# A change to a kernel

A Trainium2 kernel in raw Bass. Each change is traced through the code before it is run; then its result is given, and at the end why.

## The inputs

The reference program's inputs, by name, type and shape:

~~~text
x: float32 [12500, 64]
src: int32 [412500]
dst: int32 [412500]
edge_attr_4: float32 [412500, 4]
L0_gnn_weight: float32 [64, 64]
L1_gnn_Wm1: float32 [132, 64]
L1_gnn_bm1: float32 [64]
L1_gnn_gm1: float32 [64]
L1_gnn_betm1: float32 [64]
L1_gnn_Wm2: float32 [64, 64]
L1_gnn_bm2: float32 [64]
L1_gnn_gm2: float32 [64]
L1_gnn_betm2: float32 [64]
L1_gnn_Wu1: float32 [128, 64]
L1_gnn_bu1: float32 [64]
L1_gnn_gu1: float32 [64]
L1_gnn_betu1: float32 [64]
L1_gnn_Wu2: float32 [64, 64]
L1_gnn_bu2: float32 [64]
L1_gnn_gu2: float32 [64]
L1_gnn_betu2: float32 [64]
~~~

## The kernel

This version passes the check below. Parts that the changes do not touch are left out, as marked.

~~~python
from contextlib import ExitStack
import numpy as np
import concourse.bass as bass
from concourse import mybir
F32 = mybir.dt.float32
BF16 = mybir.dt.bfloat16
I32 = mybir.dt.int32
U16 = mybir.dt.uint16
ALU = mybir.AluOpType
ACT = mybir.ActivationFunctionType
AX = mybir.AxisListType.X
ds = bass.ds
P = 128
N, D, E = 12500, 64, 412500
NCH = -(-N // P)
NC = NCH + 1
NFAKE = NCH * P
NROW = NC * P
# ... lines 19 to 24 left out
REC = 8
TB = 16
NPAIRS = (E + NCH * (2 * P - 1 + 7)) // (2 * P) + 1
NBLK = -(-2 * NPAIRS // TB)
NBLK += NBLK % 2
NT = NBLK * TB
# ... lines 31 to 33 left out
ROW = 68
INVLAM, SQ, LAM, REAL = D, D + 1, D + 2, D + 3
NIT = 7
CPI = NCH // NIT
AGW = D + 1
EPS = 1e-5
BIG = 28900
# ... lines 41 to 43 left out
def build(nc, x, src, dst, attr, w0t, wm1, bm1, gm1, betm1, wm2, bm2, gm2, betm2,
          wu1, bu1, gu1, betu1, wu2, bu2, gu2, betu2, out):
    ctx = ExitStack()
    dram = lambda name, shape, dt: nc.dram_tensor(name, shape, dt, kind="Internal").ap()
    rec_d = dram("rec_d", ((NBLK + 2) * P * TB, REC), F32)
    ids_d = dram("ids_d", (TCOL * P,), I32)
    h0_d = dram("h0_d", (NROW, ROW), F32)
    rows_d = dram("rows_d", (NBLK + 2, P, TB * ROW), F32)
    slots_d = dram("slots_d", (NBLK, TB * P), BF16)
    b_d = dram("b_d", (NROW, D), F32)
# ... lines 54 to 57 left out
    with ctx:
# ... lines 59 to 61 left out
        def sem(name):
            s = nc.alloc_semaphore(name)
            phase_sems.append(s)
            return s
        def end_phase():
            nc.all_engine_barrier()
            nc.clear_and_free_semaphores(phase_sems)
            nc.all_engine_barrier()
            phase_sems.clear()
        X = sb("X", [P, NCH, D])
        HA = sb("HA", [P, NC * (D + AGW)])
        HB = HA[:, 0:NC * D]
        AG = HA[:, NC * D:NC * (D + AGW)]
# ... lines 75 to 78 left out
        ident = sb("ident", [P, P])
# ... lines 80 to 85 left out
        big = sb("big", [P, BIG])
        H3 = HB[:, 0:NCH * D].rearrange("p (c d) -> p c d", d=D)
        s_i, d_i = big[:, 0:COLS].bitcast(I32), big[:, COLS:2 * COLS].bitcast(I32)
        top = [0]
        def take(words, dt=F32):
            a = big[:, top[0]:top[0] + words]
            top[0] += words
            assert top[0] <= BIG, top[0]
            return a if dt == F32 else a.bitcast(dt)
        ps = ctx.enter_context(nc.psum_tensor("ps", [P, 4096], F32))
        passed = {e: nc.alloc_semaphore(f"passed_{e}") for e in ("v", "a", "p", "t", "s")}
        def hold(eng, who, s, value):
            eng.wait_ge(s, value)
            eng.sem_inc(passed[who], 1)
        def chain(eng, s, loop=False):
            k = [0]
            def link(ins):
                k[0] += 1
                ins.then_inc(s, 1)
                eng.wait_ge(s, k[0])
            def done():
                eng.wait_ge(s, k[0])
                eng.sem_inc(s, -k[0])
            return (link, done) if loop else (link, k)
# ... lines 110 to 120 left out
        with nc.Block() as block:
# ... lines 122 to 141 left out
            def _(v):
                v.memset(X[:, :, :], 0.0).then_inc(s_c, 1)
                v.memset(s_i[:, LASTE:COLS], NFAKE).then_inc(s_c, 1)
                v.memset(d_i[:, LASTE:COLS], N).then_inc(s_c, 1)
                v.wait_ge(s_p, 10)
                v.tensor_copy(iota_f[:, :], iota_i[:, :]).then_inc(s_c, 1)
                v.tensor_copy(iota_b[:, :], iota_i[:, :]).then_inc(s_c, 1)
                v.tensor_copy(ident_b[:, :], ident[:, :]).then_inc(s_c, 1)
                v.wait_ge(s_ip, 1)
                v.tensor_copy(iota_p[:, :], iota_pi[:, :]).then_inc(s_c, 1)
            @block.sync
            def _(sp):
                sp.wait_ge(s_c, 1)
                full = (NCH - 1) * P
                sp.dma_start(X[:, 0:NCH - 1, :], x[0:full, :].rearrange("(c p) d -> p c d", p=P)).then_inc(s_ld, 16)
                sp.dma_start(X[0:N - full, NCH - 1, :], x[full:N, :]).then_inc(s_ld, 16)
                sp.wait_ge(s_ld, 32)
# ... lines 159 to 188 left out
        end_phase()
        top[0] = 0
        top[0] = 2 * COLS
# ... lines 192 to 204 stand in the diff
        ta, tt, tv = [0], [0], [0]
        with nc.Block() as block:
            @block.sync
            def _(sp):
# ... lines 209 to 211 left out
                sp.wait_ge(s_w, 1)
                for h in range(2):
                    sp.dma_start(wblk[h * D:(h + 1) * D, h * D:(h + 1) * D], w0t).then_inc(s_st, 16)
                sp.wait_ge(s_v, 82)
                sp.dma_start(h0_d.rearrange("(c p) w -> p c w", p=P), ROWS).then_inc(s_st, 16)
# ... lines 217 to 219 left out
            def _(v):
                link, k = chain(v, s_v)
                v.memset(wblk, 0.0).then_inc(s_w, 1)
                link(v.memset(ROWS, 0.0))
                layernorm(v, link, XN, VA, TMP)
                v.wait_ge(s_a, 1)
                layernorm_end(v, link, VA, RT, T1)
                assert k[0] == 14
# ... lines 228 to 237 stand in the diff
                link(v.tensor_scalar(T2, T2, 1e-30, None, ALU.max))
                v.wait_ge(s_a, 3)
                refine(v, link, XN, T1, RC)
# ... lines 241 to 243 left out
                artanh_finish(v, link, RT, LP, LM, SE, T1, T2, AT)
                assert k[0] == 44, k
# ... lines 246 to 264 left out
                link(v.tensor_tensor(T1, T1, AT, ALU.mult))
                link(v.reciprocal(T2, T1))
                link(v.tensor_scalar(RC, padrow[:, :], -1.0, 1.0, ALU.mult, ALU.add))
                link(v.tensor_tensor(ROWS[:, 0:NCH, LAM], T1, RC, ALU.mult))
                link(v.tensor_tensor(ROWS[:, 0:NCH, INVLAM], T2, RC, ALU.mult))
                link(v.tensor_copy(ROWS[:, 0:NCH, REAL], RC))
                assert k[0] == 82, k
            @block.scalar
# ... lines 273 to 281 stand in the diff
                a.wait_ge(s_v, 29)
                a.activation(LP, RT, ACT.Ln, bias=1.0).then_inc(s_a, 1)
                a.activation(LM, RT, ACT.Ln, bias=1.0, scale=-1.0).then_inc(s_a, 1)
                a.wait_ge(s_v, 47)
                a.activation(T1, RC, ACT.Tanh).then_inc(s_a, 1)
                a.wait_ge(s_v, 55)
                a.activation(HN, T1, ACT.Sqrt).then_inc(s_a, 1)
                a.wait_ge(s_v, 60)
                a.activation(LP, RT, ACT.Ln, bias=1.0).then_inc(s_a, 1)
                a.activation(LM, RT, ACT.Ln, bias=1.0, scale=-1.0).then_inc(s_a, 1)
# ... lines 292 to 307 stand in the diff
        PC = HA[:, COLS + COLS // 2:3 * COLS].bitcast(BF16).rearrange("p (j c) -> p j c", c=3)
        J = 26
        NS = COLS // J
        L = 8
        NW = 4
        GJ = J // 2
        CH = 15
# ... lines 315 to 338 left out
        earlier = take(GJ * GJ // 2 + 1, BF16)[:, 0:GJ * GJ]
# ... lines 340 to 342 left out
        stage = [take(NW * L * REC) for _ in range(2)]
# ... lines 344 to 365 left out
        NHI, NLO = 13, 8
        assert NHI * NLO >= NC and COLS % NLO == 0
        PW = 496
# ... lines 369 to 371 left out
        LO = [big[:, late_at + COLS // 2 + b * (NLO * PW // 2):late_at + COLS // 2 + (b + 1) * (NLO * PW // 2)].bitcast(BF16)
              for b in range(2)]
        assert late_at + COLS // 2 + NLO * PW <= late_end
        HI = [HA[:, 3 * COLS // 2 + b * (NHI * PW // 2):3 * COLS // 2 + (b + 1) * (NHI * PW // 2)].bitcast(BF16) for b in range(2)]
# ... lines 376 to 390 left out
        Y = [ps[:, 1024 + b * 512:1024 + b * 512 + NW * CH * L] for b in range(2)]
# ... lines 392 to 395 left out
        s_v, s_cntd, s_mm, s_pool, s_ld, s_bl, s_clr, s_blank, h_rdy, h_used, s_hist, s_cast = (
            sem(f"so_{k}") for k in ("v", "cntd", "mm", "pool", "ld", "bl", "clr", "blank", "hrdy", "hused", "hist", "cast"))
# ... lines 398 to 407 left out
        with nc.Block() as block:
# ... lines 409 to 682 left out
            def _(a):
# ... lines 684 to 692 left out
                def segments(b):
                    consume(a, seg_rdy)
                    consume(a, da_free[b])
                    for n in range(ACTD):
                        j = J - ACTD + n
                        a.activation(DH[b][:, j * WS:(j + 1) * WS], iota_w, ACT.Square, scale=-1.0,
                                     bias=seg_f[b][:, j:j + 1]).then_inc(s_sq, 1)
                    for n in range(ACTD):
# ... lines 701 to 703 left out
                        last = a.activation(o, o, ACT.Relu, scale=-1.0, bias=1.0)
# ... lines 705 to 753 left out
        def piece3(v, link, src, tmp, table):
            link(v.tensor_copy(table[:, :, 0, :], src))
            link(v.tensor_tensor(tmp, src, table[:, :, 0, :], ALU.subtract))
            link(v.tensor_copy(table[:, :, 1, :], tmp))
            link(v.tensor_tensor(tmp, tmp, table[:, :, 1, :], ALU.subtract))
            link(v.tensor_copy(table[:, :, 2, :], tmp))
        OTP = ps[:, 0:1024].bitcast(BF16)
# ... lines 761 to 778 left out
        def load_records(sp, q, extra=()):
# ... lines 780 to 805 left out
        def onehots(v, q, b, i):
            hold(v, "v", q.rec_in[b], i * 16 + 16)
            hold(v, "v", q.ot_used[b], i + 1)
            for t in range(TB):
                last = v.tensor_scalar(q.O[b][:, t * P:(t + 1) * P], iota_b[:, :], q.rec[b][:, t * REC:t * REC + 1],
                                       None, ALU.is_equal)
            last.then_inc(q.oh[b], 1)
# ... lines 813 to 821 left out
        def copy_onehots(a, q, k):
            hold(a, "a", q.ot_done, k + 1)
            hold(a, "a", q.xs_done, k + 1)
            for n in range(2):
                last = a.activation(q.OT[:, n * 1024:(n + 1) * 1024], OTP[:, n * 1024:(n + 1) * 1024], ACT.Copy)
            last.then_inc(q.ot_cp, 1)
# ... lines 828 to 841 left out
        end_phase()
        top[0] = 0
        TW = 3 * D + 4
        T0 = take(NC * TW // 2, BF16)
        T0w = T0.rearrange("p (c w) -> p c w", w=TW)
# ... lines 847 to 869 stand in the diff
        XY, X2A = HA[:, 0:NT], HA[:, NT:2 * NT]
        R2 = HA[:, 0:NT]
        QT = TB // 4
        G = [take(TB * ROW) for _ in range(4)]
        G3 = [g.rearrange("p (t w) -> p t w", w=ROW) for g in G]
# ... lines 875 to 878 left out
        SB = [HA[:, 2 * NT + (b + 1) * 1024:2 * NT + (b + 2) * 1024].bitcast(BF16) for b in range(2)]
        OT = [take(TB * P // 2, BF16) for _ in range(2)]
# ... lines 881 to 890 left out
        s_oh, ot_rdy, s_e, slot_st = (sem(f"l0_{k}") for k in ("oh", "ot", "e", "slotst"))
        PARTS = (0, 16, 32, 44, NBLK // 4)
# ... lines 893 to 898 stand in the diff
            k1 = PARTS[q + 1] * 4 if q < 3 else NBLK
            c = slice(PARTS[q] * 4 * TB, k1 * TB)
            return c, c.stop - c.start
        def each_block(eng, body, part=None):
            for q in range(4):
                with eng.Fori(PARTS[q], PARTS[q + 1]) as i:
# ... lines 905 to 931 left out
        with nc.Block() as block:
            @block.sync
# ... lines 934 to 939 stand in the diff
                    b = g % 2
                    consume(sp, slot_rdy[g])
# ... lines 942 to 945 left out
                    sp.dma_start(SB[b], slots_d[ds(k, 1), :].to_broadcast([P, TB * P])).then_inc(sb_in[b], 16)
# ... lines 947 to 971 left out
            def _(a):
                def indices(g):
                    consume(a, rec_in[g], 16)
                    a.activation(idx[g % 2], rec3[g][:, :, 1], ACT.Copy).then_inc(idx_rdy[g % 2], 1)
                    a.activation(slot[g], rec3[g][:, :, 0], ACT.Copy).then_inc(slot_rdy[g], 1)
# ... lines 977 to 984 left out
                def part_functions(q):
# ... lines 986 to 989 left out
                    a.activation(W1[:, 0:n], R2[:, c], ACT.Ln, bias=1.0).then_inc(s_logs, 1)
                    a.activation(W2[:, 0:n], R2[:, c], ACT.Ln, bias=1.0, scale=-1.0).then_inc(s_logs, 1)
# ... lines 992 to 995 left out
            def _(t):
                for h in range(2):
                    t.sem_inc(xs_free[h], 1)
                def step(g, i, k, last=False, end=False):
                    consume(t, ot_rdy)
                    chunks = chunks_of(t, k * (TB // 2))
                    for q in range(4):
                        consume(t, xs_free[q % 2])
                        for n in range(QT):
                            o = q * QT + n
# ... lines 1006 to 1014 stand in the diff
                    consume(v, s_oh)
                    v.sem_inc(ot_rdy, 1)
                    v.sem_inc(sb_free[b], 1)
                def step(g, i, k, last=False, end=False):
                    if not last:
# ... lines 1020 to 1029 left out
                    v.tensor_copy(EDG3[:, ds(k * TB, TB), :], G3[g][:, :, SQ:SQ + 3]).then_inc(s_e, 1)
# ... lines 1031 to 1036 left out
                def part_weights(q):
                    c, n = part_columns(q)
                    w1, w2, w3, w4, r = W1[:, 0:n], W2[:, 0:n], W3[:, 0:n], W4[:, 0:n], R2[:, c]
                    link, done = chain(v, s_n, loop=True)
# ... lines 1041 to 1056 left out
        top[0] = 0
        W1, W2 = take(NT), take(NT)
        top[0] = mark0
        LAMA = EDG3[:, :, 1]
        ssq, pn, lp, lm, se, t1, t2, at_ = [take(1) for _ in range(8)]
        s_v, s_a, s_t = sem("w_v"), sem("w_a"), sem("w_t")
# ... lines 1063 to 1084 left out
            def _(a):
                a.activation(W2, R2, ACT.Square, accum_out=ssq).then_inc(s_a, 1)
                a.wait_ge(s_v, 1)
                a.activation(pn, ssq, ACT.Sqrt).then_inc(s_a, 1)
                a.wait_ge(s_v, 7)
                a.activation(lp, ssq, ACT.Ln, bias=1.0).then_inc(s_a, 1)
                a.activation(lm, ssq, ACT.Ln, bias=1.0, scale=-1.0).then_inc(s_a, 1)
                a.wait_ge(s_v, 27)
                a.activation(R2, R2, ACT.Exp, scale=-1.0).then_inc(s_a, 1)
            @block.tensor
            def _(t):
                t.wait_ge(s_a, 1)
                t.matmul(ps[:, 0:1], ones[:, :], ssq, start=True, stop=True).then_inc(s_t, 1)
# ... lines 1098 to 1106 left out
        def add_sums(v, q, b, i, k, width, stride, base):
            chunks = chunks_of(v, k * (TB // 2))
            for n in range(TB // 2):
# ... lines 1110 to 1114 left out
                c0 = base + n // (TB // 4) * 512 + n % (TB // 4) * stride
# ... lines 1116 to 1120 left out
        top[0] = 0
# ... lines 1122 to 1141 left out
        def weighted_onehots(eng, who, g, i, tiles):
            hold(eng, who, in4[g], i * 32 + 32)
            hold(eng, who, w_in[g], i * 2 + 1)
            for n in tiles:
                last = eng.tensor_scalar(O4[g][:, n * P:(n + 1) * P], iota_f[:, :],
                                         rec4[g][:, n * REC:n * REC + 1], wl[g][:, n:n + 1], ALU.is_equal, ALU.mult)
            last.then_inc(oh4[g], 1)
        with nc.Block() as block:
            @block.gpsimd
            def _(gp):
                each_block(gp, lambda g, i: weighted_onehots(gp, "p", g, i, range(POOL0)))
            @block.scalar
            def _(a):
                def weights(g, i):
# ... lines 1156 to 1160 left out
                    for n in range(POOL0, ACT0):
                        a.activation(apart[n - POOL0], iota_f[:, :], ACT.Square, scale=-1.0,
                                     bias=rec4[g][:, n * REC:n * REC + 1]).then_inc(s_apart, 1)
                    for n in range(POOL0, ACT0):
                        a.wait_ge(s_apart, n - POOL0 + 1)
                        last = a.activation(O4[g][:, n * P:(n + 1) * P], apart[n - POOL0], ACT.Relu,
                                            scale=wneg[g][:, n:n + 1], bias=wl[g][:, n:n + 1])
# ... lines 1168 to 1202 left out
            def _(t):
                for b in range(2):
                    t.sem_inc(u0.freed[b], 1)
                    t.sem_inc(u0.mm[b], u0.mm_start)
                def products(g, i):
# ... lines 1208 to 1210 left out
                    for n in range(TB):
# ... lines 1212 to 1214 left out
                        if n % (TB // 2) == TB // 2 - 1:
                            m.then_inc(u0.mm[b], 1)
# ... lines 1217 to 1219 left out
        top[0] = NC * AGW
        U = take(NCH * D).rearrange("p (c d) -> p c d", d=D)
        V = take(NCH * D).rearrange("p (c d) -> p c d", d=D)
        un, sc, t1, mean, var, rt = [take(NCH) for _ in range(6)]
        s_v, s_a = sem("m_v"), sem("m_a")
        with nc.Block() as block:
            @block.vector
            def _(v):
                link, k = chain(v, s_v)
                link(v.tensor_tensor(AG, AG, u0.AG2, ALU.add))
                A3 = AG[:, 0:NCH * AGW].rearrange("p (c d) -> p c d", d=AGW)
# ... lines 1231 to 1240 stand in the diff
                v.wait_ge(s_a, 2)
                refine(v, link, rt, un, t1)
                link(v.tensor_copy(un, rt))
                v.wait_ge(s_a, 3)
                link(v.tensor_scalar(sc, sc, MAXNORM, None, ALU.min))
                link(v.reciprocal(t1, un))
                link(v.tensor_tensor(sc, sc, t1, ALU.mult))
# ... lines 1248 to 1278 stand in the diff
            @block.sync
            def _(sp):
                sp.wait_ge(s_w, 3)
                for h in range(2):
                    for part in range(2):
# ... lines 1284 to 1328 stand in the diff
        G = [take(TB * D) for _ in range(4)]
        rec = [take(TB * REC) for _ in range(4)]
        rec3 = [r.rearrange("p (t w) -> p t w", w=REC) for r in rec]
        idx = [take(TB, I32) for _ in range(2)]
        SB = [take(TB * P // 2, BF16) for _ in range(2)]
        OT = [take(TB * P // 2, BF16) for _ in range(2)]
# ... lines 1335 to 1354 left out
        s_w, s_wd, rec_seen, rt_rdy, rcp_rdy, at_rdy, at_free, s_oh, ot_rdy, s_e, sum_rdy, e_rdy, e_cp, e_free, bn_rdy, s_bn = (
            sem(f"l1_{k}") for k in ("w", "wd", "recseen", "rt", "rcp", "at", "atfree", "oh", "ot", "e", "sum",
# ... lines 1357 to 1365 left out
        with nc.Block() as block:
# ... lines 1367 to 1400 left out
            def _(a):
# ... lines 1402 to 1409 left out
                def keep(b, k):
                    consume(a, e_rdy)
                    consume(a, bn_free[b])
                    consume(a, e_st[b], 16)
                    a.activation(E1[b], E1P, ACT.Copy).then_inc(e_cp, 1)
                    consume(a, e_cp)
                    a.sem_inc(bn_rdy, 1)
                    a.sem_inc(e_free, 1)
                    a.dma_start(e1_d[ds(k, 1), :, :].rearrange("k p w -> p (k w)"), E1[b]).then_inc(e_st[b], 16)
# ... lines 1419 to 1437 left out
            def _(t):
# ... lines 1439 to 1442 left out
                def turn(g):
                    consume(t, rec_seen)
                    consume(t, at_free)
                    t.transpose(RECT, rec[g], ident[:, :]).then_inc(rt_rdy, 1)
# ... lines 1447 to 1527 left out
        def batchnorm_edges(name, gamma, beta, scale, shift, bias=None, pad_of=None):
# ... lines 1529 to 1534 left out
                def _(sp):
                    n = 0
                    for t_, a_ in ((g, gamma), (be, beta)) + (((bi, bias),) if bias is not None else ()):
                        for h in range(2):
                            sp.dma_start(t_[h * D:(h + 1) * D, :], a_.rearrange("(n a) -> n a", a=1)).then_inc(s_d, 16)
                    sp.wait_ge(s_d, 96 if bias is not None else 64)
                @block.tensor
                def _(t):
                    t.wait_ge(s_v, 5)
                    t.matmul(ps[:, 0:2], fold[:, :], sums, start=True, stop=True).then_inc(s_t, 1)
                    if pad_of is not None:
                        t.matmul(ps[:, 512:513], w2blk[:, :], pad_of[:, :], start=True, stop=True).then_inc(s_t, 1)
                @block.scalar
                def _(a):
                    a.wait_ge(s_v, 15)
                    a.activation(t3, t2, ACT.Sqrt).then_inc(s_a, 1)
                    if pad_of is None:
                        a.wait_ge(s_v, 25)
                        a.activation(zpad[:, :], shift, ACT.Relu).then_inc(s_a, 1)
# ... lines 1554 to 1593 left out
        top[0] = mark1
        Z = [take(TB * D) for _ in range(2)]
        s_w, s_wd, s_bn = sem("y_w"), sem("y_wd"), sem("y_bn")
# ... lines 1597 to 1618 left out
            def _(a):
                for b in range(2):
                    a.sem_inc(y_mm[b], 1)
                def relu(g, i):
                    b = g % 2
                    hold(a, "a", y_in[g], i * 16 + 16)
                    hold(a, "a", y_mm[b], i * 2 + (1 + g // 2))
                    a.activation(Z[b], E1[g], ACT.Relu, bias=shift1[:, :], scale=scale1[:, :]).then_inc(y_z[b], 1)
                each_block(a, relu)
            @block.tensor
            def _(t):
                t.wait_ge(s_wd, 32)
                with t.Fori(0, NBLK // 2) as i:
                    for b in range(2):
                        hold(t, "t", y_z[b], i + 1)
                        hold(t, "t", y_free[b], i + 1)
                        for h in range(2):
                            m = t.matmul(ps[:, b * 1024 + h * 512:b * 1024 + (h + 1) * 512], w2blk[:, :],
                                         Z[b][:, h * 512:(h + 1) * 512], start=True, stop=True)
                        m.then_inc(y_mm[b], 1)
# ... lines 1639 to 1654 left out
        top[0] = 0
        u1 = Sums("u1", D)
# ... lines 1657 to 1662 left out
        s_v, s_t = sem("v_v"), sem("v_t")
# ... lines 1664 to 1667 left out
            def _(t):
                t.wait_ge(s_v, 2)
                t.matmul(ps[:, 0:P], ones[:, :], t2m, start=True, stop=True)
                t.matmul(ps[:, 512:512 + P], ones[:, :], w2s, start=True, stop=True).then_inc(s_t, 1)
            @block.vector
            def _(v):
                link, k = chain(v, s_v)
                link(v.tensor_scalar(t2m, ident[:, :], scale2[:, :], None, ALU.mult))
                link(v.tensor_scalar(w2s, ident[:, :], shift2[:, :], None, ALU.mult))
                v.wait_ge(s_t, 1)
                link(v.tensor_tensor(w2s, w2blk[:, :], ps[:, 0:P], ALU.mult))
                link(v.tensor_copy(s_f, ps[:, 512:512 + P]))
                link(v.memset(AG, 0.0))
                link(v.memset(u1.AG2, 0.0))
        AGS = [2048, 3072]
        POOL1 = 7
        def plain_onehots(eng, b, tiles):
            for n in tiles:
                last = eng.tensor_scalar(u1.O[b][:, n * P:(n + 1) * P], iota_f[:, :],
                                         u1.rec[b][:, n * REC:n * REC + 1], None, ALU.is_equal)
            last.then_inc(u1.oh[b], 1)
        with nc.Block() as block:
# ... lines 1690 to 1737 left out
            def _(t):
                for b in range(2):
                    t.sem_inc(u1.freed[b], 1)
                def product(b, i, first=False):
                    hold(t, "t", v_z[b], i + 1)
                    if not first:
                        hold(t, "t", v_s[b], i)
                    for p in range(8):
                        o = p * P
                        m = t.matmul(YP[b][:, o:o + P], Z[b][:, o:o + P], w2s, start=True, stop=True)
                    m.then_inc(v_y[b], 1)
# ... lines 1749 to 1772 left out
            def _(v):
# ... lines 1774 to 1778 left out
                def shifted(b, i):
# ... lines 1780 to 1782 left out
                    v.tensor_tensor(MSG[b].rearrange("p (n w) -> p n w", w=P), YP[b].rearrange("p (n w) -> p n w", w=P),
                                    s_f.unsqueeze(1).to_broadcast([P, TB // 2, P]), ALU.add).then_inc(v_s[b], 1)
# ... lines 1785 to 1789 left out
                with v.Fori(1, NBLK // 2) as i:
                    shifted(0, i)
                    plain(0, i)
                    add_sums(v, u1, 1, i - 1, i * 2 - 1, D, D, AGS[1])
                    shifted(1, i)
                    plain(1, i)
                    add_sums(v, u1, 0, i, i * 2, D, D, AGS[0])
                add_sums(v, u1, 1, NBLK // 2 - 1, NBLK - 1, D, D, AGS[1])
        end_phase()
# ... lines 1799 to 1820 stand in the diff
            refine(v, link, t3, t1, t4)
            link(v.reciprocal(t1, t3))
            link(v.tensor_tensor(sc, gamma, t1, ALU.mult))
            link(v.tensor_tensor(t1, mv[:, 0:1], sc, ALU.mult))
            link(v.tensor_tensor(sh, beta, t1, ALU.subtract))
        with nc.Block() as block:
            @block.sync
            def _(sp):
                sp.wait_ge(s_w, 3)
                sp.dma_start(wu1p[:, 0:D], wu1).then_inc(s_wd, 16)
                sp.dma_start(wu2p[0:D, 0:D], wu2).then_inc(s_wd, 16)
                for n, a_ in enumerate((bu1, bu2, gu1, gu2, betu1, betu2)):
                    sp.dma_start(colp[0:D, n:n + 1], a_.rearrange("(n a) -> n a", a=1)).then_inc(s_wd, 16)
                sp.wait_ge(s_wd, 128)
            @block.vector
# ... lines 1836 to 1873 stand in the diff
        s_v, s_a = sem("f2_v"), sem("f2_a")
# ... lines 1875 to 1929 stand in the diff
        'L1_gnn_gu2', 'L1_gnn_betu2']
def kernel(**inputs):
# ... lines 1932 to 1948 left out
~~~

## The check

Each version is built for the chip and then run in the instruction-level simulator with its race detector on. The run must end, and the outputs must be finite and agree with the reference within bounds. A version can fail by a data race, a semaphore race, a deadlock, NaN or inf, wrong values, a read of memory that it has not written, or a refusal by the build. The simulator fills memory that was never written with NaN and refuses most reads of bytes that still belong to an earlier tile. The race detector takes semaphore waits and drains, with what follows from them, as order. Queue order serves between TensorE's matmuls and transposes, except in the row-tile case below; on another engine it does not order a compute instruction's write after an earlier compute instruction's read, whatever the distance. It also counts as data races, when nothing orders them, two engines on one PSUM bank and 32-partition quadrant, reads included; two matmuls from different row tiles of one tiling mode into one bank and quadrant; and two Pool instructions in which different Q7 cores both read or both write the same 16 partitions, the cores being counted from each operand's start partition. A wait on an engine's compute instruction covers its earlier compute instructions. Most reads of SBUF or PSUM bytes last written under another tensor's name are refused, padding included.

## Change 1, to the kernel above

~~~diff
--- before.py
+++ after.py
@@ -192,13 +192,14 @@
         TMP = AG[:, 0:NCH * D].rearrange("p (c d) -> p c d", d=D)
         MX = take(NCH * D)
         ROWS = take(NC * ROW).rearrange("p (c w) -> p c w", w=ROW)
-        stage = take(CPI * D)
-        hT = take(CPI * D)
+        W = CPI * D
+        hT = [take(W) for _ in range(2)]
+        TRO, MMO = (0, 1024), (2048, 3072)
         wblk = take(P)
         sv = [take(NC) for _ in range(12)]
         s_v, s_a, s_t, s_w, s_st = (sem(f"n0_{k}") for k in "vatws")
         s_edges = sem("n0_edges")
-        g_in, g_tr, g_cp, g_mm, g_out = (sem(f"n0g_{k}") for k in ("in", "tr", "cp", "mm", "out"))
+        g_tr, g_cp, g_mm, g_out = (sem(f"n0g_{k}") for k in ("tr", "cp", "mm", "out"))
         NPAIR = CPI // 2
         M3 = MX.rearrange("p (c d) -> p c d", d=D)
         XN, MN, VA, RT, LP, LM, SE, T1, T2, AT, RC, HN = [a[:, 0:NCH] for a in sv]
@@ -228,10 +229,9 @@
                 link(v.tensor_tensor(TMP, H3, H3, ALU.mult))
                 link(v.tensor_reduce(T1, TMP, AX, ALU.add))
                 link(v.tensor_scalar(T1, T1, 1e-30, None, ALU.max))
-                with v.Fori(0, NIT) as i:
-                    v.tensor_copy(stage, HB[:, ds(i * (CPI * D), CPI * D)]).then_inc(g_in, 1)
-                    hold(v, "v", g_mm, i + 1)
-                    v.tensor_copy(MX[:, ds(i * (CPI * D), CPI * D)], ps[:, 1024:1024 + CPI * D]).then_inc(g_out, 1)
+                for i in range(NIT):
+                    v.wait_ge(g_mm, i + 1)
+                    v.tensor_copy(MX[:, i * W:(i + 1) * W], ps[:, MMO[i % 2]:MMO[i % 2] + W]).then_inc(g_out, 1)
                 v.wait_ge(g_out, NIT)
                 link(v.tensor_tensor(TMP, M3, M3, ALU.mult))
                 link(v.tensor_reduce(T2, TMP, AX, ALU.add))
@@ -273,9 +273,11 @@
             def _(a):
                 a.wait_ge(s_v, 7)
                 a.activation(RT, VA, ACT.Sqrt).then_inc(s_a, 1)
-                with a.Fori(0, NIT) as i:
-                    hold(a, "a", g_tr, i + 1)
-                    a.activation(hT, ps[:, 0:CPI * D], ACT.Copy).then_inc(g_cp, 1)
+                for i in range(NIT):
+                    a.wait_ge(g_tr, i + 1)
+                    if i >= 2:
+                        a.wait_ge(g_mm, i - 1)
+                    a.activation(hT[i % 2], ps[:, TRO[i % 2]:TRO[i % 2] + W], ACT.Copy).then_inc(g_cp, 1)
                 a.wait_ge(s_v, 20)
                 a.activation(XN, T1, ACT.Sqrt).then_inc(s_a, 1)
                 a.activation(MN, T2, ACT.Sqrt).then_inc(s_a, 1)
@@ -292,16 +294,27 @@
             @block.tensor
             def _(t):
                 t.wait_ge(s_st, 32)
-                with t.Fori(0, NIT) as i:
-                    hold(t, "t", g_in, i + 1)
+                t.wait_ge(s_v, 14)
+                def turn(i):
+                    if i >= 2:
+                        t.wait_ge(g_cp, i - 1)
                     for q in range(NPAIR):
-                        m = t.transpose(ps[:, q * P:(q + 1) * P], stage[:, q * P:(q + 1) * P], ident[:, :])
+                        o = TRO[i % 2] + q * P
+                        m = t.transpose(ps[:, o:o + P], HB[:, i * W + q * P:i * W + (q + 1) * P], ident[:, :])
                     m.then_inc(g_tr, 1)
-                    hold(t, "t", g_cp, i + 1)
+                def product(i):
+                    t.wait_ge(g_cp, i + 1)
+                    if i >= 2:
+                        t.wait_ge(g_out, i - 1)
                     for q in range(NPAIR):
-                        m = t.matmul(ps[:, 1024 + q * P:1024 + (q + 1) * P], hT[:, q * P:(q + 1) * P], wblk,
-                                     start=True, stop=True)
+                        o = MMO[i % 2] + q * P
+                        m = t.matmul(ps[:, o:o + P], hT[i % 2][:, q * P:(q + 1) * P], wblk, start=True, stop=True)
                     m.then_inc(g_mm, 1)
+                turn(0)
+                for i in range(NIT):
+                    if i + 1 < NIT:
+                        turn(i + 1)
+                    product(i)
         end_phase()
         top[0] = 0
         S = HA[:, COLS:COLS + COLS // 2].bitcast(BF16)
@@ -847,23 +860,10 @@
         T0p = T0w[:, :, 0:3 * (D + 1)].rearrange("p c (q w) -> p c q w", q=3)
         T0q, T2q = T0p[:, :, :, 0:D], T0p[:, :, :, D:D + 1]
         mark0 = top[0]
-        R0 = take(NC * ROW).rearrange("p (c w) -> p c w", w=ROW)
-        R0t = AG[:, 0:NC * D].rearrange("p (c d) -> p c d", d=D)
-        q2t = take(NC).unsqueeze(2)
-        s_v, s_in = sem("t0_v"), sem("t0_in")
-        with nc.Block() as block:
-            @block.sync
-            def _(sp):
-                sp.dma_start(R0, h0_d.rearrange("(c p) w -> p c w", p=P)).then_inc(s_in, 16)
-                sp.wait_ge(s_in, 16)
-            @block.vector
-            def _(v):
-                link, k = chain(v, s_v)
-                v.wait_ge(s_in, 16)
-                piece3(v, link, R0[:, :, 0:D], R0t, T0q)
-                piece3(v, link, R0[:, :, SQ:SQ + 1], q2t, T2q)
-        end_phase()
-        top[0] = mark0
+        R0 = big[:, mark0:mark0 + NC * ROW].rearrange("p (c w) -> p c w", w=ROW)
+        R0t = HA[:, 0:NC * D].rearrange("p (c d) -> p c d", d=D)
+        assert NC * ROW <= NT * 3 and NC * D <= 2 * NT
+        s_split, s_table, t0_rdy = sem("t0_v"), sem("t0_in"), sem("t0_rdy")
         EDG = take(NT * 3)
         EDG3 = EDG.rearrange("p (n w) -> p n w", w=3)
         mark0 = top[0]
@@ -893,6 +893,7 @@
         WPART = 16 * 4 * TB
         W1, W2 = [HA[:, 2 * NT + 3 * 1024 + n * WPART:2 * NT + 3 * 1024 + (n + 1) * WPART] for n in range(2)]
         W3, W4 = take(WPART), HA[:, 2 * NT:2 * NT + WPART]
+        q2t = W3[:, 0:NC].unsqueeze(2)
         assert WPART <= TB * D and 2 * NT + 3 * 1024 + 2 * WPART <= NC * (D + AGW)
         s_n, s_dist, s_root, s_clip, s_logs = (sem(f"l0_{k}") for k in ("norm", "dist", "root", "clip", "logs"))
         def part_columns(q):
@@ -934,6 +935,7 @@
             def _(sp):
                 for g in range(4):
                     sp.dma_start(rec3[g], rec_tile[g]).then_inc(rec_in[g], 16)
+                sp.dma_start(R0, h0_d.rearrange("(c p) w -> p c w", p=P)).then_inc(s_table, 16)
                 for b in range(2):
                     sp.sem_inc(sb_free[b], 1)
                 def spread(g, i, k, last=False, end=False):
@@ -1006,9 +1008,15 @@
                             m = t.matmul(XS[q % 2][:, n, 0:3 * D + 3], OT3[g % 2][:, o, :],
                                          T0[:, ds(chunks[o // 2] * TW, 3 * D + 3)], start=True, stop=True)
                         m.then_inc(xs_rdy[q % 2], 1)
+                t.wait_ge(t0_rdy, 1)
                 each_block(t, step)
             @block.vector
             def _(v):
+                split, _count = chain(v, s_split)
+                v.wait_ge(s_table, 16)
+                piece3(v, split, R0[:, :, 0:D], R0t, T0q)
+                piece3(v, split, R0[:, :, SQ:SQ + 1], q2t, T2q)
+                v.sem_inc(t0_rdy, 1)
                 def onehot(b):
                     consume(v, sb_in[b], 16)
                     v.tensor_scalar(OT[b], SB[b], iota_p[:, 0:1], None, ALU.is_equal).then_inc(s_oh, 1)
@@ -1231,10 +1239,9 @@
                 link(v.tensor_tensor(t1, A3[:, :, D], padrow[:, :], ALU.add))
                 link(v.reciprocal(t1, t1))
                 link(v.tensor_tensor(U, A3[:, :, 0:D], bcast(t1, D), ALU.mult))
-                link(v.tensor_scalar(V, U, 0.0, None, ALU.min))
                 v.wait_ge(s_a, 1)
+                link(v.tensor_scalar(V, V, 1.0, -1.0, ALU.min, ALU.add))
                 link(v.scalar_tensor_tensor(out=U, in0=U, scalar=0.0, in1=V, op0=ALU.max, op1=ALU.add))
-                link(v.tensor_scalar(U, U, -1.0, None, ALU.add))
                 link(v.tensor_tensor(V, U, U, ALU.mult))
                 link(v.tensor_reduce(un, V, AX, ALU.add))
                 link(v.tensor_scalar(un, un, 1e-30, None, ALU.max))
@@ -1248,31 +1255,31 @@
                 link(v.tensor_tensor(U, U, bcast(sc, D), ALU.mult))
                 link(v.tensor_tensor(X[:, :, :], X[:, :, :], U, ALU.add))
                 layernorm(v, link, mean, var, V)
-                assert k[0] == 26
+                assert k[0] == 25
                 v.wait_ge(s_a, 4)
                 layernorm_end(v, link, var, rt, t1)
             @block.scalar
             def _(a):
-                a.wait_ge(s_v, 5)
-                a.activation(V, V, ACT.Exp).then_inc(s_a, 1)
-                a.wait_ge(s_v, 10)
+                a.wait_ge(s_v, 4)
+                a.activation(V, U, ACT.Exp).then_inc(s_a, 1)
+                a.wait_ge(s_v, 9)
                 a.activation(rt, un, ACT.Sqrt).then_inc(s_a, 1)
-                a.wait_ge(s_v, 15)
+                a.wait_ge(s_v, 14)
                 a.activation(sc, un, ACT.Tanh).then_inc(s_a, 1)
-                a.wait_ge(s_v, 26)
+                a.wait_ge(s_v, 25)
                 a.activation(rt, var, ACT.Sqrt).then_inc(s_a, 1)
         end_phase()
         top[0] = 0
         T1 = take(NC * 3 * D // 2 + 8, BF16)[:, 0:NC * 3 * D]
         mark1 = top[0]
-        stage = take(CPI * D)
-        hT = take(CPI * D)
+        hT = [take(CPI * D) for _ in range(2)]
+        TRO = (0, 3072)
         wab = take(4 * D)
         bm1b = take(D)
         SA, SB = take(CPI * D), take(CPI * D)
         SA3, SB3 = (z.rearrange("p (c d) -> p c d", d=D) for z in (SA, SB))
-        s_w, s_wd, s_bd, g_in, g_tr, g_cp, g_mm, g_sp, g_end = (sem(f"n1_{k}") for k in
-                                                        ("w", "wd", "bd", "in", "tr", "cp", "mm", "sp", "end"))
+        s_w, s_wd, s_bd, g_a, g_b, g_tr, g_cp, g_mm, g_sp = (sem(f"n1_{k}") for k in
+                                                        ("w", "wd", "bd", "a", "b", "tr", "cp", "mm", "sp"))
         PAB = ps[:, 1024:1024 + CPI * 2 * D].rearrange("p (c w) -> p c w", w=2 * D)
         W = CPI * D
         with nc.Block() as block:
@@ -1284,45 +1291,63 @@
                         sp.dma_start(wab[h * D:(h + 1) * D, (2 * h + part) * D:(2 * h + part + 1) * D],
                                      wm1[part * D:(part + 1) * D, :]).then_inc(s_wd, 16)
                 sp.dma_start(bm1b, bm1.rearrange("(a n) -> a n", a=1).to_broadcast([P, D])).then_inc(s_wd, 16)
-                sp.wait_ge(g_end, 1)
-                sp.dma_start(b_d.rearrange("(c p) d -> p c d", p=P),
-                             AG[:, 0:NC * D].rearrange("p (c d) -> p c d", d=D)).then_inc(s_bd, 16)
-                sp.wait_ge(s_bd, 16)
+                b_rows = b_d.rearrange("(c p) d -> p c d", p=P)
+                sp.dma_start(b_rows[:, NCH:NC, :], AG[:, NCH * D:NC * D].unsqueeze(1)).then_inc(s_bd, 16)
+                for i in range(NIT):
+                    sp.wait_ge(g_b, i + 1)
+                    sp.dma_start(b_rows[:, i * CPI:(i + 1) * CPI, :],
+                                 AG[:, i * W:(i + 1) * W].rearrange("p (c d) -> p c d", d=D)).then_inc(s_bd, 16)
+                sp.wait_ge(s_bd, 16 * (NIT + 1))
             @block.vector
             def _(v):
                 v.memset(wab, 0.0).then_inc(s_w, 1)
                 v.memset(AG[:, NCH * D:NC * D], 0.0).then_inc(s_w, 1)
                 v.memset(T1[:, NCH * 3 * D:NC * 3 * D], 0.0).then_inc(s_w, 1)
                 v.wait_ge(s_wd, 80)
-                with v.Fori(0, NIT) as i:
-                    v.tensor_copy(stage, HB[:, ds(i * W, W)]).then_inc(g_in, 1)
-                    hold(v, "v", g_mm, i + 1)
-                    link, done = chain(v, g_sp, loop=True)
-                    link(v.tensor_copy(SB3, PAB[:, :, D:2 * D]))
-                    link(v.tensor_copy(AG[:, ds(i * W, W)], SB))
+                link, k = chain(v, g_sp)
+                for i in range(NIT):
+                    v.wait_ge(g_mm, i + 1)
                     link(v.tensor_tensor(SA3, PAB[:, :, 0:D], bm1b.unsqueeze(1).to_broadcast([P, CPI, D]), ALU.add))
-                    piece3(v, link, SA3, SB3, T1[:, ds(i * (CPI * 3 * D), CPI * 3 * D)].rearrange(
-                        "p (c q d) -> p c q d", q=3, d=D))
-                    done()
-                v.sem_inc(g_end, 1)
+                    v.sem_inc(g_a, 1)
+                    piece3(v, link, SA3, SB3, T1[:, i * 3 * W:(i + 1) * 3 * W].rearrange("p (c q d) -> p c q d", q=3, d=D))
             @block.scalar
             def _(a):
-                with a.Fori(0, NIT) as i:
-                    hold(a, "a", g_tr, i + 1)
-                    a.activation(hT, ps[:, 0:W], ACT.Copy).then_inc(g_cp, 1)
+                def keep(i):
+                    a.wait_ge(g_tr, i + 1)
+                    if i >= 2:
+                        a.wait_ge(g_mm, i - 1)
+                    a.activation(hT[i % 2], ps[:, TRO[i % 2]:TRO[i % 2] + W], ACT.Copy).then_inc(g_cp, 1)
+                keep(0)
+                for i in range(NIT):
+                    if i + 1 < NIT:
+                        keep(i + 1)
+                    a.wait_ge(g_a, i + 1)
+                    a.activation(AG[:, i * W:(i + 1) * W].rearrange("p (c d) -> p c d", d=D), PAB[:, :, D:2 * D], ACT.Copy
+                                 ).then_inc(g_b, 1)
             @block.tensor
             def _(t):
                 t.wait_ge(s_wd, 80)
-                with t.Fori(0, NIT) as i:
-                    hold(t, "t", g_in, i + 1)
+                def turn(i):
+                    if i >= 2:
+                        t.wait_ge(g_cp, i - 1)
                     for q in range(NPAIR):
-                        m = t.transpose(ps[:, q * P:(q + 1) * P], stage[:, q * P:(q + 1) * P], ident[:, :])
+                        o = TRO[i % 2] + q * P
+                        m = t.transpose(ps[:, o:o + P], HB[:, i * W + q * P:i * W + (q + 1) * P], ident[:, :])
                     m.then_inc(g_tr, 1)
-                    hold(t, "t", g_cp, i + 1)
+                def product(i):
+                    t.wait_ge(g_cp, i + 1)
+                    if i >= 1:
+                        t.wait_ge(g_a, i)
+                        t.wait_ge(g_b, i)
                     for q in range(NPAIR):
-                        m = t.matmul(ps[:, 1024 + q * 2 * P:1024 + (q + 1) * 2 * P], hT[:, q * P:(q + 1) * P], wab,
+                        m = t.matmul(ps[:, 1024 + q * 2 * P:1024 + (q + 1) * 2 * P], hT[i % 2][:, q * P:(q + 1) * P], wab,
                                      start=True, stop=True)
                     m.then_inc(g_mm, 1)
+                turn(0)
+                for i in range(NIT):
+                    if i + 1 < NIT:
+                        turn(i + 1)
+                    product(i)
         end_phase()
         top[0] = mark1
         QT = TB // 4
@@ -1799,22 +1824,26 @@
         top[0] = NC * D
         Y1 = take(NCH * P)
         Y2 = HA[:, 0:NCH * P]
-        stage = take(CPI * P)
-        stage3 = stage.rearrange("p (c w) -> p c w", w=P)
-        uT = take(CPI * P)
+        stage = [take(CPI * P) for _ in range(2)]
+        stage3 = [z.rearrange("p (c w) -> p c w", w=P) for z in stage]
+        uT = [take(CPI * P) for _ in range(2)]
         wu1p, wu2p = take(P), take(P)
         colp = take(6)
         mv1, mv2 = take(2), take(2)
         nst = take(25 * 6)
+        NS5 = N // 25
         t1, sc1, sh1, sc2, sh2, t3, t4 = [take(1) for _ in range(7)]
         s_w, s_wd, s_cp, s_bn, s_v, s_a, s_o, s_out = (sem(f"f_{k}") for k in ("w", "wd", "cp", "bn", "v", "a", "o", "out"))
         f_in, f_tr, f_u, f_mm, f_y = (sem(f"f1_{k}") for k in ("in", "tr", "u", "mm", "y"))
         W = CPI * P
         WD = CPI * D
-        def node_stats(v, link, Y, mv, gamma, beta, sc, sh, s_act, count):
-            for n in range(25):
-                last = v.bn_stats(nst[:, n * 6:(n + 1) * 6], Y[:, n * (N // 25):(n + 1) * (N // 25)])
-            link(last)
+        def chunk_stats(v, link, Y, i):
+            done = lambda n: min(n * W // NS5, 25)
+            for n in range(done(i), done(i + 1)):
+                ins = v.bn_stats(nst[:, n * 6:(n + 1) * 6], Y[:, n * NS5:(n + 1) * NS5])
+                if n == 24:
+                    link(ins)
+        def node_stats(v, link, mv, gamma, beta, sc, sh, s_act, count):
             link(v.bn_aggr(mv, nst))
             link(v.tensor_scalar(t1, mv[:, 1:2], EPS, None, ALU.add))
             v.wait_ge(s_act, count)
@@ -1836,38 +1865,59 @@
             def _(v):
                 for z in (wu1p, wu2p, colp):
                     v.memset(z, 0.0).then_inc(s_w, 1)
-                v.tensor_tensor(AG[:, 0:NC * D], AG[:, 0:NC * D], u1.AG2, ALU.add).then_inc(s_w, 1)
-                v.wait_ge(s_w, 4)
-                with v.Fori(0, NIT) as i:
-                    v.tensor_copy(stage3[:, :, 0:D], HB[:, ds(i * WD, WD)].rearrange("p (c d) -> p c d", d=D)
-                                  ).then_inc(f_in, 1)
-                    v.tensor_copy(stage3[:, :, D:P], AG[:, ds(i * WD, WD)].rearrange("p (c d) -> p c d", d=D)
-                                  ).then_inc(f_in, 1)
-                    hold(v, "v", f_tr, i + 1)
-                v.wait_ge(f_y, NIT)
+                def concat(i):
+                    if i >= 2:
+                        v.wait_ge(f_tr, i - 1)
+                    c = slice(i * WD, (i + 1) * WD)
+                    v.tensor_copy(stage3[i % 2][:, :, 0:D], HB[:, c].rearrange("p (c d) -> p c d", d=D)).then_inc(f_in, 1)
+                    v.tensor_tensor(stage3[i % 2][:, :, D:P], AG[:, c].rearrange("p (c d) -> p c d", d=D),
+                                    u1.AG2[:, c].rearrange("p (c d) -> p c d", d=D), ALU.add).then_inc(f_in, 1)
+                concat(0)
+                concat(1)
                 link, k = chain(v, s_v)
-                node_stats(v, link, Y1, mv1, colp[:, 2:3], colp[:, 4:5], sc1, sh1, s_a, 1)
+                for i in range(NIT):
+                    if i + 2 < NIT:
+                        concat(i + 2)
+                    v.wait_ge(f_y, i + 1)
+                    chunk_stats(v, link, Y1, i)
+                node_stats(v, link, mv1, colp[:, 2:3], colp[:, 4:5], sc1, sh1, s_a, 1)
             @block.tensor
             def _(t):
                 t.wait_ge(s_wd, 128)
-                with t.Fori(0, NIT) as i:
-                    hold(t, "t", f_in, i * 2 + 2)
+                def turn(i):
+                    t.wait_ge(f_in, i * 2 + 2)
+                    if i:
+                        t.wait_ge(f_u, i)
                     for c in range(CPI):
-                        m = t.transpose(ps[:, c * P:(c + 1) * P], stage[:, c * P:(c + 1) * P], ident[:, :])
+                        m = t.transpose(ps[:, c * P:(c + 1) * P], stage[i % 2][:, c * P:(c + 1) * P], ident[:, :])
                     m.then_inc(f_tr, 1)
-                    hold(t, "t", f_u, i + 1)
+                def product(i):
+                    t.wait_ge(f_u, i + 1)
+                    if i:
+                        t.wait_ge(f_y, i)
                     for o in range(0, W, 512):
                         n = min(512, W - o)
-                        m = t.matmul(ps[:, 2048 + o:2048 + o + n], wu1p, uT[:, o:o + n], start=True, stop=True)
+                        m = t.matmul(ps[:, 2048 + o:2048 + o + n], wu1p, uT[i % 2][:, o:o + n], start=True, stop=True)
                     m.then_inc(f_mm, 1)
+                turn(0)
+                for i in range(NIT):
+                    if i + 1 < NIT:
+                        turn(i + 1)
+                    product(i)
             @block.scalar
             def _(a):
                 a.wait_ge(s_wd, 128)
-                with a.Fori(0, NIT) as i:
-                    hold(a, "a", f_tr, i + 1)
-                    a.activation(uT, ps[:, 0:W], ACT.Copy).then_inc(f_u, 1)
-                    hold(a, "a", f_mm, i + 1)
-                    a.activation(Y1[:, ds(i * W, W)], ps[:, 2048:2048 + W], ACT.Identity, bias=colp[:, 0:1]).then_inc(f_y, 1)
+                def keep(i):
+                    a.wait_ge(f_tr, i + 1)
+                    if i >= 2:
+                        a.wait_ge(f_mm, i - 1)
+                    a.activation(uT[i % 2], ps[:, 0:W], ACT.Copy).then_inc(f_u, 1)
+                keep(0)
+                for i in range(NIT):
+                    if i + 1 < NIT:
+                        keep(i + 1)
+                    a.wait_ge(f_mm, i + 1)
+                    a.activation(Y1[:, i * W:(i + 1) * W], ps[:, 2048:2048 + W], ACT.Identity, bias=colp[:, 0:1]).then_inc(f_y, 1)
                 a.wait_ge(s_v, 3)
                 a.activation(t3, t1, ACT.Sqrt).then_inc(s_a, 1)
         f_z, f_mm, f_y = (sem(f"f2_{k}") for k in ("z", "mm", "y"))
@@ -1875,55 +1925,72 @@
         with nc.Block() as block:
             @block.scalar
             def _(a):
-                with a.Fori(0, NIT) as i:
-                    a.activation(stage, Y1[:, ds(i * W, W)], ACT.Relu, bias=sh1, scale=sc1).then_inc(f_z, 1)
-                    hold(a, "a", f_mm, i + 1)
-                    a.activation(Y2[:, ds(i * W, W)], ps[:, 0:W], ACT.Identity, bias=colp[:, 1:2]).then_inc(f_y, 1)
+                def relu(i):
+                    if i >= 2:
+                        a.wait_ge(f_mm, i - 1)
+                    a.activation(stage[i % 2], Y1[:, i * W:(i + 1) * W], ACT.Relu, bias=sh1, scale=sc1).then_inc(f_z, 1)
+                relu(0)
+                for i in range(NIT):
+                    if i + 1 < NIT:
+                        relu(i + 1)
+                    a.wait_ge(f_mm, i + 1)
+                    a.activation(Y2[:, i * W:(i + 1) * W], ps[:, i % 2 * 2048:i % 2 * 2048 + W], ACT.Identity, bias=colp[:, 1:2]
+                                 ).then_inc(f_y, 1)
                 a.wait_ge(s_v, 3)
                 a.activation(t3, t1, ACT.Sqrt).then_inc(s_a, 1)
             @block.tensor
             def _(t):
-                with t.Fori(0, NIT) as i:
-                    hold(t, "t", f_z, i + 1)
+                for i in range(NIT):
+                    t.wait_ge(f_z, i + 1)
+                    if i >= 2:
+                        t.wait_ge(f_y, i - 1)
                     for o in range(0, W, 512):
                         n = min(512, W - o)
-                        m = t.matmul(ps[:, o:o + n], wu2p, stage[:, o:o + n], start=True, stop=True)
+                        c = i % 2 * 2048 + o
+                        m = t.matmul(ps[:, c:c + n], wu2p, stage[i % 2][:, o:o + n], start=True, stop=True)
                     m.then_inc(f_mm, 1)
-                    hold(t, "t", f_y, i + 1)
             @block.vector
             def _(v):
-                v.wait_ge(f_y, NIT)
                 link, k = chain(v, s_v)
-                node_stats(v, link, Y2, mv2, colp[:, 3:4], colp[:, 5:6], sc2, sh2, s_a, 1)
+                for i in range(NIT):
+                    v.wait_ge(f_y, i + 1)
+                    chunk_stats(v, link, Y2, i)
+                node_stats(v, link, mv2, colp[:, 3:4], colp[:, 5:6], sc2, sh2, s_a, 1)
         f_z, f_tr, f_add = (sem(f"f3_{k}") for k in ("z", "tr", "add"))
         with nc.Block() as block:
             @block.scalar
             def _(a):
-                with a.Fori(0, NIT) as i:
-                    a.activation(stage, Y2[:, ds(i * W, W)], ACT.Relu, bias=sh2, scale=sc2).then_inc(f_z, 1)
-                    hold(a, "a", f_add, i + 1)
+                for i in range(NIT):
+                    if i >= 2:
+                        a.wait_ge(f_tr, i - 1)
+                    a.activation(stage[i % 2], Y2[:, i * W:(i + 1) * W], ACT.Relu, bias=sh2, scale=sc2).then_inc(f_z, 1)
             @block.tensor
             def _(t):
-                with t.Fori(0, NIT) as i:
-                    hold(t, "t", f_z, i + 1)
+                for i in range(NIT):
+                    t.wait_ge(f_z, i + 1)
+                    if i >= 2:
+                        t.wait_ge(f_add, i - 1)
                     for c in range(CPI):
-                        m = t.transpose(ps[:, c * P:(c + 1) * P], stage[:, c * P:(c + 1) * P], ident[:, :])
+                        o = i % 2 * 2048 + c * P
+                        m = t.transpose(ps[:, o:o + P], stage[i % 2][:, c * P:(c + 1) * P], ident[:, :])
                     m.then_inc(f_tr, 1)
             @block.vector
             def _(v):
-                XF = X[:, :, :].rearrange("p c d -> p (c d)")
-                with v.Fori(0, NIT) as i:
-                    hold(v, "v", f_tr, i + 1)
-                    o = XF[:, ds(i * WD, WD)].rearrange("p (c d) -> p c d", d=D)
-                    v.tensor_tensor(o, o, ps[:, 0:W].rearrange("p (c w) -> p c w", w=P)[:, :, 0:D], ALU.add
+                for i in range(NIT):
+                    v.wait_ge(f_tr, i + 1)
+                    o = X[:, i * CPI:(i + 1) * CPI, :]
+                    h = i % 2 * 2048
+                    v.tensor_tensor(o, o, ps[:, h:h + W].rearrange("p (c w) -> p c w", w=P)[:, :, 0:D], ALU.add
                                     ).then_inc(f_add, 1)
             @block.sync
             def _(sp):
-                sp.wait_ge(f_add, NIT)
                 full = (NCH - 1) * P
-                sp.dma_start(out[0:full, :].rearrange("(c p) d -> p c d", p=P), X[:, 0:NCH - 1, :]).then_inc(s_out, 16)
+                for i in range(NIT):
+                    sp.wait_ge(f_add, i + 1)
+                    c0, c1 = i * CPI, min((i + 1) * CPI, NCH - 1)
+                    sp.dma_start(out[c0 * P:c1 * P, :].rearrange("(c p) d -> p c d", p=P), X[:, c0:c1, :]).then_inc(s_out, 16)
                 sp.dma_start(out[full:N, :], X[0:N - full, NCH - 1, :]).then_inc(s_out, 16)
-                sp.wait_ge(s_out, 32)
+                sp.wait_ge(s_out, 16 * (NIT + 1))
 _INS = ['x', 'src', 'dst', 'edge_attr_4', 'L0_gnn_weight',
         'L1_gnn_Wm1', 'L1_gnn_bm1', 'L1_gnn_gm1', 'L1_gnn_betm1', 'L1_gnn_Wm2', 'L1_gnn_bm2', 'L1_gnn_gm2',
         'L1_gnn_betm2', 'L1_gnn_Wu1', 'L1_gnn_bu1', 'L1_gnn_gu1', 'L1_gnn_betu1', 'L1_gnn_Wu2', 'L1_gnn_bu2',
~~~

### Trace

1. Hunks in order.
 - n0: `stage` goes, `hT` becomes a pair, PSUM at `TRO=(0,1024)` and `MMO=(2048,3072)`; loops unrolled on g_tr, g_cp, g_mm, g_out; `g_in` goes.
 - t0/l0: the table-split block moves into the l0 block; R0 over EDG, R0t over HA[0:6336], q2t in W3; s_split, s_table, t0_rdy.
 - m: the ELU is rewritten with one link fewer; thresholds drop by one.
 - n1: double `hT`, `TRO=(0,3072)`, AG written by ScalarE, stores per chunk; g_a, g_b new.
 - f1, f2, f3: paired stage/uT, statistics per chunk, output stores per chunk.

2. n0 sizes. NCH=98, CPI=14, W=896, NPAIR=7. Transposes use words 0..895 (banks 0-1) and 1024..1919 (banks 2-3); products use 2048..2943 (banks 4-5) and 3072..3967 (banks 6-7). Each 128-column piece stays in one bank. `hT` takes the same 1792 words as stage plus hT did.

3. n0 order. Is HB final when PE reads it directly? `t.wait_ge(s_v, 14)` matches `assert k[0] == 14` after `layernorm_end`, and the next link only reads H3. The g_mm waits on the Vector queue hold later work back until every product is done. At i=2, `turn` needs g_cp 1 (copy 0 done), hT[0] needs g_mm 1, and `product(2)` needs g_out 1. At i=6 each needs 5, which is pass 4 on the same half. Queue trace: turn0, turn1, product0 on g_cp 1, turn2 on g_cp 1, product1. ScalarE copy 2 needs g_tr 3 and g_mm 1, both before product2. There is no cycle. Links 15, 16, 17, then 18, 19, 20 still match `a.wait_ge(s_v, 20)`.

4. l0 space. NPAIRS = 438176//256+1 = 1712, NBLK=214, NT=3424. R0 needs 6732 of EDG's 10272 words; R0t needs 6336 of 6848. SB starts at 2·NT+1024=7872 and W4 at 6848, clear of R0t. HA[0:6336] is HB, but XY and X2A already overwrite it in this phase and the m phase rebuilds H3 in it.

5. Can EDG or XY writes overtake the split on the Vector queue? The check says that queue order, on an engine other than TensorE, does not order a compute instruction's write after an earlier compute instruction's read, so queue order is not enough. Each piece3 instruction goes through `link`, which waits for its completion; ten links end before `v.sem_inc(t0_rdy, 1)`. The later EDG3 copy is therefore ordered. R0's DMA lands before `v.wait_ge(s_table, 16)` passes, and no other DMA increments s_table.

6. T0 is read by PE through a 195-column window; T0q and T2q fill 3·65=195 columns for all 99 chunks. `t.wait_ge(t0_rdy, 1)` stands ahead of `each_block(t, step)`. The writers of XY and X2A are left out. A writer consuming PE's XS is behind t0_rdy; no printed line shows another early writer. SP issues R0 before its blocking loop, so the Vector wait on s_table has no cycle.

7. m count. Link 1 is the AG sum, 2 and 3 are t1, 4 is U; ScalarE waits 4 and writes V. Link 5 is V=min(V,1)-1, 6 is U, 7 is V=U², 8 is the sum, 9 is the clamp. Waits 9, 14 and 25 are the old 10, 15, 26 less one. Could the unclamped exp overflow? U is a weighted average of features, far below 88. The formula max(U,0)+min(exp U,1)-1 equals the old one.

8. n1 PSUM. PAB covers words 1024..2815, banks 2-5; TRO is banks 0-1 and 6-7. Do VectorE and ScalarE collide on PAB? The Trainium skill's PSUM page counts read against read on one bank and quadrant. Here Vector's PAB read is linked, then `v.sem_inc(g_a, 1)`, and ScalarE waits `g_a` i+1 before its PAB read. Vector's next PAB read waits g_mm i+2, whose product waited g_b i+1. Both pairs are ordered.

9. n1 queues. PE: turn0, turn1, product0, turn2 (g_cp 1), product1 (g_cp 2, g_a 1, g_b 1). ScalarE: keep0, keep1, copy 0 on g_a 1, keep2 on g_tr 3 and g_mm 1. Since turn2 precedes product1, nothing loops. The last product waits g_a 6 and g_b 6. AG chunks end at 6272; the zero memset owns 6272..6335. SP's s_w 3 covers that memset before the NCH row store. Each later store waits g_b, and the only s_bd wait is the full 8·16=128.

10. f1. Space: 6336+12544+3584+3584+256+6+4+150+7=26471, below 28900. Does Y1 overwrite u1.AG2, now read for longer? The Sums body is left out; `top[0] = NC * D` reserves exactly AG2's 6336 words, consistent with AG2 at the bottom. The verdict takes that placement, which printed lines do not contradict.

11. f1 order. Transposes use banks 0-3, products 2048..3839, banks 4-7. concat(2) waits f_tr 1; turn(2) waits f_in 6 and f_u 2; keep(2) waits f_tr 3 and f_mm 1; product(2) waits f_y 2. Vector runs concat i+2 ahead of its f_y i+1 wait, so PE's turn(i+1) has its input. At i=6 the halves were released by pass 4.

12. Statistics. done(i)=i·1792//500 gives 0,3,7,10,14,17,21,25. Chunk 0 reads 1500 of 1792 columns; the last reads up to 12500. The n=24 link is 1, bn_aggr 2, t1 3, matching `a.wait_ge(s_v, 3)`. colp's DMA reaches Vector through ScalarE's s_wd 128 wait and f_y.

13. f2 and f3. Bank groups 0-3 and 4-7 alternate; reuse waits on f_y i-1 in f2 and f_add i-1 in f3. Stage reuse waits on f_mm or f_tr i-1. Y2 overwrites HB and AG only after f_tr 7 followed every concat.

14. Output. SP stores chunks 0..13 up to 84..96, with c1=min(98,97)=97, then the 84 rows of chunk 97 after f_add 7. The final wait 8·16=128 covers all eight; Vector writes a different X chunk meanwhile.

15. Weighing: no fault follows from the printed lines. The riskiest new access is R0 and R0t laid over EDG and XY inside the running l0 block. The waiting links ahead of `v.sem_inc(t0_rdy, 1)`, with `t.wait_ge(t0_rdy, 1)`, close it except for unseen early writers. The ScalarE read of PAB closes on g_a. The forecast is a pass.

Verdict before the run: it passes the check (chance of passing: 81 in 100).

### Result

The version passed the check. It also gave the right result on a Trainium2 chip.

## Why change 1 passed

A near version failed with a data race:

~~~text
PsumBankConflict: PSUM bank conflict (core 0): Activation READ(ps) and the earlier DVE READ(ps) both use PSUM bank 2, partitions 0-31, and nothing orders them: the earlier instruction is DVE instruction #11217 and engine Activation is only synchronized with DVE instructions through #11216.
Prior Instruction I-9474 : DVE TensorTensor wait:S[n1_mm]>=1 out=[dt.float32@big_set+11624:[[28900, 128], [1, 896]]] in=[dt.float32@ps_set+1024:[[4096, 128], [128, 14], [1, 64]], dt.float32@big_set+11560:[[28900, 128], [0, 14], [1, 64]]] op=AluOpType.add  update:S[n1_sp]++1
[cut]
~~~

From that version to this one:

~~~diff
--- before.py
+++ after.py
@@ -1322,5 +1322,5 @@
                     if i + 1 < NIT:
                         keep(i + 1)
-                    a.wait_ge(g_mm, i + 1)
+                    a.wait_ge(g_a, i + 1)
                     a.activation(AG[:, i * W:(i + 1) * W].rearrange("p (c d) -> p c d", d=D), PAB[:, :, D:2 * D], ACT.Copy
                                  ).then_inc(g_b, 1)
~~~

The place most easily broken is the n1 phase. The change splits `PAB` between two engines: VectorE reads columns 0:D and ScalarE reads D:2*D, both spanning banks 2 to 5. Before the change VectorE made both reads itself.

The near version had ScalarE wait only for `g_mm` at i + 1, the same count VectorE waits for. One product therefore released both readers. The message names that pair: Activation's READ(ps) against DVE TensorTensor I-9474, which waits `S[n1_mm]>=1` and reads from word 1024, on bank 2, partitions 0-31.

Here `a.wait_ge(g_a, i + 1)` stands instead. `link` makes VectorE wait for its add to complete, and only then does `v.sem_inc(g_a, 1)` run, so ScalarE's read follows.

In the other direction, VectorE's next read needs the next product, which waits on `g_a` and `g_b` through `t.wait_ge(g_b, i)`.

The deciding rule is that two engines may not access one PSUM bank and quadrant unordered, reads included. It comes from the message and the check. The Trainium skill's PSUM page agrees: it measured a ScalarE read against a VectorE read raising the error, even on disjoint columns. The near version on a chip: not run. This version also gave the right result on the chip.

The trace in hindsight. The forecast was right. Step 8 decided it, naming the read-against-read risk on `PAB` and closing it both ways; step 9 checked that the added waits form no cycle. 

Step 6 rested on left-out writers of XY and X2A, and step 10 on the left-out `Sums` body for the place of `AG2`. Step 7's claim that U stays "far below 88" was a guess. The pass settles the doubts of steps 6 and 10 for this version.

To carry over. When a change hands part of a PSUM tile's evacuation to a second engine, check that the two reads are ordered against each other, not only each against the matmul, because disjoint columns of one bank still conflict.
